# A change to a kernel

A Trainium2 kernel in raw Bass. Each change is traced through the code before it is run; then its result is given, and at the end why.

## The inputs

From the reference program:

~~~python
kernel_name = 'mk_flamingo_gated_d1_seqx_r4_95759a'
_drawn_inputs = setup_inputs
def setup_inputs(seed: int=0):
    np.random.seed(seed)
    _w = jnp.asarray
    def _rec_inputs():
        import jax
        import jax.numpy as jnp
        _rk = jax.random.key(seed)
        x = 7.22e-05 + 1 * jax.random.normal(jax.random.fold_in(_rk, 1), (16, 128, 512), jnp.float32)
        _lenS = 128 - jax.random.randint(jax.random.fold_in(_rk, 7), (16,), 0, max(1, 128 // 4) + 1, jnp.int32)
        _lenS2 = 128 - jax.random.randint(jax.random.fold_in(_rk, 8), (16,), 0, max(1, 128 // 4) + 1, jnp.int32)
        _ctx_2048P = jax.random.normal(jax.random.fold_in(_rk, 11), (16, 16, 512), jnp.float32)
        _ctx_2048c = jax.random.dirichlet(jax.random.fold_in(_rk, 511), 0.3 * jnp.ones((16,), jnp.float32), (16, 128))
        _ctx_2048t = jnp.einsum('bsk,bkd->bsd', _ctx_2048c, _ctx_2048P)
        _ctx_2048t = _ctx_2048t * jax.lax.rsqrt(jnp.mean(jnp.square(_ctx_2048t)) + 1e-12) * 0.953939
        ctx_2048 = 4.13588e-05 + 0.999923 * (_ctx_2048t + 0.3 * jax.random.normal(jax.random.fold_in(_rk, 611), (16, 128, 512), jnp.float32))
        _g = jax.random.normal(jax.random.fold_in(_rk, 9001), (2, 1), jnp.float32)
        _g = jnp.sign(_g) * jnp.maximum(jnp.abs(_g), 1.0) + (_g == 0) * 1.0
        g_xattn = _g[0]
        g_ffn = _g[1]
        return (x, ctx_2048, g_xattn, g_ffn)
    x, ctx_2048, g_xattn, g_ffn = _rec_inputs()
    def _L0_xattn_setup():
        import jax, jax.numpy as jnp
        import numpy as np
        N_HEAD = 8
        key = jax.random.key(seed)
        k1, k2, k3 = jax.random.split(key, 3)
        b, d, m = (4, 256, 512)
        c, n = (256, 512)
        q = jax.random.normal(k1, (b, d, m), dtype=jnp.float32)
        k = jax.random.normal(k2, (d // d * b, d, n), dtype=jnp.float32).reshape(b, d, n)
        v = jax.random.normal(k3, (b, c, n), dtype=jnp.float32)
        return {'q': q, 'k': k, 'v': v}
    _L0_xattn_all = _L0_xattn_setup()
    _L0_xattn_in = {k: v for k, v in _L0_xattn_all.items() if k in ()}
    del _L0_xattn_all
    def _L0_ffn_setup():
        import jax, jax.numpy as jnp
        import numpy as np
        B, S, H, E = (4, 512, 512, 8)
        key = jax.random.key(seed)
        k_x, k_wg, k_w, k_b = jax.random.split(key, 4)
        x = jax.random.normal(k_x, (B, S, H), dtype=jnp.float32)
        wg = jax.random.normal(k_wg, (H, E), dtype=jnp.float32) * (1.0 / np.sqrt(H))
        W = jax.random.normal(k_w, (E, H, H), dtype=jnp.float32) * (1.0 / np.sqrt(H))
        b = jax.random.normal(k_b, (E, H), dtype=jnp.float32) * 0.01
        return {'x': x, 'wg': wg, 'W': W, 'b': b}
    _L0_ffn_all = _L0_ffn_setup()
    _L0_ffn_in = {k: v for k, v in _L0_ffn_all.items() if k in ('wg', 'W', 'b')}
    del _L0_ffn_all
    return {'x': x, 'ctx_2048': ctx_2048, 'g_xattn': g_xattn, 'g_ffn': g_ffn, 'L0_ffn_wg': _L0_ffn_in['wg'], 'L0_ffn_W': _L0_ffn_in['W'], 'L0_ffn_b': _L0_ffn_in['b']}
def setup_inputs(seed=0):
    import zlib
    import numpy as np
    out = dict(_drawn_inputs(seed))
    spreads = {}
    factors = {'L0_ffn_b': 8.0}
    for name, (base, spread) in spreads.items():
        noise = np.random.default_rng([zlib.crc32(name.encode()), seed]).standard_normal(out[name].shape)
        drawn = base * np.exp(spread * noise) if base else spread * noise
        out[name] = jnp.asarray(drawn.astype(out[name].dtype))
    for name, factor in factors.items():
        out[name] = (out[name] * factor).astype(out[name].dtype)
    return out
~~~

## The kernel

This version passes the check below. Parts that the changes do not touch are left out, as marked.

~~~python
import concourse.bass as bass
from concourse import mybir
from contextlib import ExitStack
F32, BF16, I32, U32 = mybir.dt.float32, mybir.dt.bfloat16, mybir.dt.int32, mybir.dt.uint32
ALU = mybir.AluOpType
ACT = mybir.ActivationFunctionType
AX = mybir.AxisListType
NB, ROWS, DM = 16, 128, 512
NH, DH = 8, 16
NG, NJ = 2, 4
NC = DM // 128
STEPS = NG * NC
# ... lines 13 to 16 left out
KS = TERMS * DH
KA = 128
EPS = 1e-5
NE = 8
NT = NB * ROWS
CAP = NT
TILE, ENTRY = 128, 32
WIDE = 16
NSLOT = NT // TILE + NE - 1
GROUPS = ((0, 8), (8, 12), (12, 14), (14, 16))
ROUTED = (9, 13, 15, None)
RANKED = (10, 14, 15, None)
def full_tiles(batches):
    return -(-(batches * ROWS - (TILE - 1) * NE) // TILE)
PHASES = ((1, 0, full_tiles(12)), (2, full_tiles(12), full_tiles(14) - full_tiles(12)),
          (3, full_tiles(14), NSLOT - full_tiles(14)))
FIRST_LATE = PHASES[2][1]
NONE = 2 * NT
REC = 2 * DM
# ... lines 36 to 42 stand in the diff
           "t30", "t31", "t32", "t33", "t40", "t41", "t42", "turn0", "t43", "t50", "t51", "t52", "t53",
           "t60", "t61", "t62", "t63", "t70", "t71", "t72", "t73", "rows")
SLOT = {e: (1, 0, 2)[n % 3] for n, e in enumerate(ENTRIES)}
NUMBER = {name: n for n, name in enumerate(e for e in ENTRIES if e[0] == "t" and e[:4] != "turn")}
def holder(name, route, rows, rows_in_last):
    here = ENTRIES[:ENTRIES.index(name)]
    for e in reversed(here):
        if SLOT[e] == SLOT[name] and (e != "route" or route) and (e != "rows" or rows):
            return e, 0
    for e in reversed(ENTRIES):
        if SLOT[e] == SLOT[name] and e != "route" and (e != "rows" or rows_in_last):
            return e, RING_BATCH
def phase_of(s):
    return next(n for n, (_, first, slots) in enumerate(PHASES) if first <= s < first + slots)
class Batch:
    def __init__(self, i, p):
        self.i, self.p = i + p // 2, p % 2
        self.b = self.i * 2 + self.p
    def known(self, b):
        return isinstance(self.b, int) and self.b == b
    def plus(self, n):
        return Batch(self.i, self.p + n) if n >= 0 else Batch(self.i - 1, self.p + n + 2)
# ... lines 65 to 67 left out
    def add(self, op):
        op.then_inc(self.sem, 1)
        self.n += 1
    def settle(self):
        self.eng.wait_ge(self.sem, self.base + self.n)
def wait(eng, sem, value):
    if not isinstance(value, int) or value > 0:
        eng.wait_ge(sem, value)
def stand_alone(eng):
    eng.nop(nofuse=True)
# ... lines 78 to 83 left out
def build(nc, x_rows, x_perm, k_perm, v_t, w_t, wg_t, bias, g_attn, g_ffn, out):
    ctx = ExitStack()
    with ctx:
        def sb(name, shape, dt=F32):
            return ctx.enter_context(nc.sbuf_tensor(name, shape, dt))
        def sem(name):
            return ctx.enter_context(nc.semaphore(name))
        parts_dram = nc.dram_tensor("parts_dram", [NB, 2, NP, ROWS, DM], BF16, kind="Internal").ap()
        recs_dram = nc.dram_tensor("recs_dram", [NT, REC], F32, kind="Internal").ap()
        table_dram = nc.dram_tensor("table_dram", [NE * CAP, WIDE], I32, kind="Internal").ap()
# ... lines 94 to 96 left out
        earlier = sb("earlier", [128, 128], BF16)
# ... lines 98 to 106 left out
        minus = sb("minus", [128, 1])
# ... lines 108 to 112 left out
        none_i = sb("none_i", [128, 256], I32)
        wg_sb = sb("wg_sb", [128, NC, NE])
        w_sb = sb("w_sb", [128, NC, NE, DM])
# ... lines 116 to 181 left out
        ps_scores = ctx.enter_context(nc.psum_tensor("ps_scores", [128, 2, 2, DM], F32))
        ps_ring = ctx.enter_context(nc.psum_tensor("ps_ring", [128, 3, DM], F32))
# ... lines 184 to 187 left out
        table_set = sem("table_set")
# ... lines 189 to 192 left out
        w_loaded = sem("w_loaded")
# ... lines 194 to 198 left out
        pool_const = sem("pool_const")
# ... lines 200 to 211 left out
        ranks_full, ranks_taken = sem("ranks_full"), sem("ranks_taken")
        shift_ready = sem("shift_ready")
        scores_ready, exp_done, pv_done = sem("scores_ready"), sem("exp_done"), sem("pv_done")
        low_read, high_read = sem("low_read"), sem("high_read")
        low_turned, high_turned = sem("low_turned"), sem("high_turned")
        inverted, spread = sem("inverted"), sem("spread")
        recip_ready, x1_done = sem("recip_ready"), sem("x1_done")
# ... lines 219 to 230 left out
        rec_in = [sem(f"rec_in{r}") for r in range(NREC)]
        f_xt_full, f_xt_ready = sem("f_xt_full"), sem("f_xt_ready")
        y_full, y_ready = sem("y_full"), sem("y_ready")
        y_stored = [sem(f"y_stored{r}") for r in range(NREC)]
# ... lines 235 to 237 left out
        POOL_CONSTS = 15
        block = ctx.enter_context(nc.Block())
        rows_bank, route_bank, last_bank = ps_ring[:, SLOT["rows"]], ps_ring[:, SLOT["route"]], ps_ring[:, 1]
        def turned_bank(s):
            return ps_xt[:, s % 2] if s > 0 else ps_ring[:, 0]
# ... lines 243 to 259 left out
        def _(sp):
            def load_rows_keys(B):
                wait(sp, rest_ready, B.b * 2)
                if not isinstance(B.b, int):
                    stand_alone(sp)
                sp.dma_start(xp_in[:], x_perm[bass.ds(B.b, 1)].rearrange("o p m -> (o p) m")).then_inc(xk_in, 16)
                sp.dma_start(k_in[:], k_perm[bass.ds(B.b, 1)].rearrange("o p m -> (o p) m")).then_inc(xk_in, 16)
            def load_values(B):
                wait(sp, v_ready, B.b)
                if not isinstance(B.b, int):
                    stand_alone(sp)
                sp.dma_start(v_in[:].rearrange("p c g j d -> p (c g j d)"),
                             v_t[bass.ds(B.b, 1)].rearrange("o p m -> (o p) m")).then_inc(v_loaded, 16)
            def load_residual(B):
                wait(sp, low_added if not B.known(NB - 1) else x1_done, B.b)
                if not isinstance(B.b, int):
                    stand_alone(sp)
                sp.dma_start(x_in[:], x_rows[bass.ds(B.b, 1)].rearrange("o p m -> (o p) m")).then_inc(x_loaded, 16)
# ... lines 278 to 287 left out
            def load_stack(B, g):
                wait(sp, parts_out, B.b * 16)
                if not isinstance(B.b, int):
                    stand_alone(sp)
                wait(sp, scores_ready, B.b * (2 * STEPS) + (STEPS * (g + 1) - 4 * STEPS))
                if not isinstance(B.b, int):
                    stand_alone(sp)
# ... lines 295 to 299 left out
            def store_recips(B, g):
                wait(sp, recips_in[g], B.b * (16 * NJ))
                if not isinstance(B.b, int):
                    stand_alone(sp)
                sp.wait_ge(sums_inverted[g], B.b + 1)
                stand_alone(sp)
                sp.dma_start(recip_dram[g].rearrange("j (t c) -> (j t) c", c=DM // 32), sums[:, g]).then_inc(recips_out[g], 16)
            def spread_recips(B, g):
                wait(sp, (low_added, x1_done)[g], B.b)
                if not isinstance(B.b, int):
                    stand_alone(sp)
                sp.wait_ge(recips_out[g], B.b * 16 + 16)
                stand_alone(sp)
                for j in range(NJ):
                    at = 32 * j + g * DH
                    sp.dma_start(scale[at:at + DH, g], recip_dram[g, j].partition_broadcast(DH)).then_inc(recips_in[g], 16)
            def load_shift(B, g):
                sp.wait_ge(shift_ready, B.b * 2 + (g + 1))
                if not isinstance(B.b, int):
                    stand_alone(sp)
# ... lines 320 to 330 stand in the diff
                sp.dma_start(recs_dram[bass.ds(B.b * ROWS, ROWS)], rec[:, B.p]).then_inc(rec_out[B.p], 16)
            load_rows_keys(Batch(0, 0))
            sp.dma_start(gates[:, 0:1], g_attn.partition_broadcast(128)).then_inc(consts_in, 16)
# ... lines 334 to 350 left out
            for g in range(NG):
                load_stack(Batch(0, 1), g)
            load_values(Batch(0, 1))
# ... lines 354 to 375 stand in the diff
                if B.known(0):
                    sp.wait_ge(dve_const, DVE_CONSTS)
                if not isinstance(B.b, int) or B.b + 2 < NB:
                    load_stack(B.plus(2), 0)
                if not B.known(NB - 1):
                    load_shift(B.plus(1), 0)
                if not isinstance(B.b, int) or B.b + 4 < NB:
                    load_rows_keys(B.plus(4))
# ... lines 384 to 391 stand in the diff
                        for s in range(2):
# ... lines 393 to 402 stand in the diff
            for r in range(NREC):
                sp.wait_ge(y_stored[r], 16 * len(range(r, NSLOT, NREC)))
        @block.gpsimd
        def _(pool):
            chain = Chain(pool, pool_chain)
            steps = [lambda: nc.gpsimd.memset(identity[:], 0.0),
# ... lines 409 to 415 left out
                     lambda: nc.gpsimd.memset(minus[:], -1.0),
                     lambda: nc.gpsimd.iota(none_i[:], [[0, 256]], base=NONE, channel_multiplier=0),
# ... lines 418 to 423 left out
                     lambda: nc.gpsimd.iota(entries[:].rearrange("p b o -> p (b o)"), [[0, NB * WIDE]], base=0,
                                            channel_multiplier=0),
                     lambda: nc.gpsimd.iota(entries[:, :, 0], [[ROWS, NB]], base=0, channel_multiplier=1),
                     lambda: nc.gpsimd.iota(slot_tokens[:].rearrange("p q o -> p (q o)"), [[0, ENTRY * WIDE]], base=NONE,
# ... lines 428 to 430 left out
            assert len(steps) == POOL_CONSTS
            for n, step in enumerate(steps):
                step().then_inc(pool_const, 1)
                pool.wait_ge(pool_const, n + 1)
            def rstd(B, stats, mv, rs, done, scale):
                pool.wait_ge(stats, B.b + 1)
                stand_alone(pool)
                chain.add(nc.gpsimd.tensor_scalar(rs[:, 0:1], mv[:, 1:2], EPS, scale, ALU.add, ALU.mult))
# ... lines 439 to 447 stand in the diff
            def rstd2(B):
                wait(pool, xn2_ready, B.b)
                rstd(B, ln2_stats, mv2, rs2, ln2_rstd, 1.0)
            def copy_values(B):
                pool.wait_ge(v_loaded, B.b * 16 + 16)
                wait(pool, pv_done, (B.b - 1) * STEPS)
                stand_alone(pool)
                chain.add(nc.gpsimd.tensor_copy(v_ones[:, B.p, :, 0, :, 0:DH], v_in[:, :, 0]))
                nc.gpsimd.tensor_copy(v_ones[:, B.p, :, 1, :, DH:2 * DH], v_in[:, :, 1]).then_inc(v_ready, 1)
            def rests(B):
                for n, (s, src) in enumerate(((1, k_in), (0, qn))):
                    pool.wait_ge(high_cast, B.b * 2 + (n + 1))
                    wait(pool, low_ready, B.b * 2)
                    nc.gpsimd.tensor_tensor(resid[:, s], src[:], parts[:, s, 0], ALU.subtract).then_inc(rest_ready, 1)
            def lows(B):
# ... lines 463 to 466 left out
                pool.dma_start(parts_dram[bass.ds(B.b, 1)].rearrange("o s t p m -> p (o s t) m"),
                               parts[:].rearrange("p s t m -> p (s t) m")).then_inc(parts_out, 16)
            def add_low(B):
                pool.wait_ge(low_read, B.b + 1)
                stand_alone(pool)
                pool.wait_ge(recips_in[0], B.b * (16 * NJ) + 16 * NJ)
                stand_alone(pool)
                wait(pool, rec_out[B.p], B.i * 16)
                if not isinstance(B.b, int):
                    stand_alone(pool)
                chain.add(nc.gpsimd.tensor_tensor(rec[:, B.p, DM:2 * DM], low_num[:], scale[:, 0], ALU.mult))
# ... lines 478 to 481 left out
            def add_high(B):
                pool.wait_ge(high_read, B.b + 1)
# ... lines 484 to 523 left out
            def spread_sums(B, g):
                pool.wait_ge(inverted, (B.b - TURNED) * 2 + (g + 1))
                if g == 0:
                    wait(pool, recip_ready, B.b - TURNED)
                to = 0 if g == 0 else DH
                nc.gpsimd.tensor_copy(recip_turned[:].rearrange("p (t c) -> p t c", c=32)[:, :, to:to + DH],
                                      recip[:, g].unsqueeze(2).to_broadcast([128, DM // 32, DH])).then_inc(spread, 1)
            def read_slots(phase):
                if phase > 0:
                    pool.wait_ge(cols_ready, phase)
                    chain.add(nc.gpsimd.iota(slot_tokens[:, :, 0], [[0, ENTRY]], base=NONE, channel_multiplier=0))
                    chain.settle()
                pool.wait_ge(slots_ready, phase + 1)
                pool.wait_ge(table_out, 16 * GROUPS[PHASES[phase][0]][1])
                pool.indirect_dma_start(slot_tokens[:].rearrange("p q o -> p (q o)"), None, table_blocks,
                                        bass.IndirectOffsetOnAxis(ap=slot_block[:, 0:1], axis=0),
                                        bounds_check=NE * CAP // ENTRY - 1, oob_is_err=False).then_inc(tokens_in, 16)
# ... lines 541 to 543 left out
            def gather(s):
                phase, r = phase_of(s), s % NREC
                wait(pool, y_ready, s - (NREC - 1))
                group, first, _ = PHASES[phase]
# ... lines 548 to 551 left out
            def scatter(s):
                phase, r = phase_of(s), s % NREC
                col = s - PHASES[phase][1]
                pool.wait_ge(y_ready, s + 1)
                pool.indirect_dma_start(out, bass.IndirectOffsetOnAxis(ap=token_cols[:, phase, col:col + 1], axis=0),
                                        y_out[r], None,
                                        bounds_check=NT - 1, oob_is_err=False).then_inc(y_stored[r], 16)
# ... lines 559 to 573 left out
            def end(B):
# ... lines 575 to 577 left out
                read_slots(0)
# ... lines 579 to 581 left out
                for s in range(NREC):
                    gather(s)
                number_places(2)
# ... lines 585 to 591 stand in the diff
                split_maxima(B, 1)
                load_shift(B, 1)
                if prep:
                    rstd1(B.plus(3))
                if B.known(RANKED[1]):
# ... lines 597 to 610 left out
                if B.known(RANKED[0]):
                    pool.wait_ge(table_set, 16)
                    number_places(0)
                if isinstance(B.b, int) and RANKED[0] <= B.b < RANKED[0] + 3:
                    first = 3 * (B.b - RANKED[0])
                    store_tokens(first, min(first + 3, GROUPS[0][1]))
                if not by_transfer(B):
                    spread_sums(B, 0)
# ... lines 619 to 628 stand in the diff
                if s + NREC == FIRST_LATE:
# ... lines 630 to 640 stand in the diff
                act.wait_ge(ln1_rstd, B.b + 1)
                wait(act, rest_ready, B.b * 2)
                nc.scalar.activation(qn[:], xp_in[:], ACT.Identity, bias=rs1[:, 2:3], scale=rs1[:, 1:2]).then_inc(qn_ready, 1)
            def norm2(B):
                act.wait_ge(ln2_rstd, B.b + 1)
                nc.scalar.activation(rec[:, B.p, 0:DM], rec[:, B.p, DM:2 * DM], ACT.Identity, bias=rs2[:, 2:3],
                                     scale=rs2[:, 1:2]).then_inc(xn2_ready, 1)
# ... lines 648 to 650 left out
            def cast_high(B, s):
                src, ready, value = ((qn, qn_ready, B.b + 1), (k_in, xk_in, B.b * 32 + 32))[s]
                act.wait_ge(ready, value)
                wait(act, parts_out, B.b * 16 - 16)
                if B.known(1):
# ... lines 656 to 661 left out
            def read_low(B):
                act.wait_ge(pv_done, B.b * STEPS + NC)
                wait(act, low_added, B.b)
                nc.scalar.mul(low_num[:], ps_pv[:], (low_gate if by_transfer(B) else low_only)[:]).then_inc(low_read, 1)
            def read_high(B):
                act.wait_ge(pv_done, B.b * STEPS + STEPS)
                wait(act, x1_done, B.b)
                nc.scalar.mul(high_num[:], last_bank if B.known(NB - 1) else ps_pv[:], (high_gate if by_transfer(B) else high_only)[:]).then_inc(high_read, 1)
            def exp_gates(group):
                first, end = GROUPS[group]
                act.wait_ge(top_ready, group + 1)
                nc.scalar.activation(gate_exp[:, first:end], below_top[:, first:end], ACT.Exp).then_inc(gate_summed, 1)
            def evacuate(s, bank):
                act.wait_ge(f_xt_full, s + 1)
                wait(act, y_full, s - 1)
                nc.scalar.copy(f_xt[:, s % 2].rearrange("p c n -> p (c n)"), bank).then_inc(f_xt_ready, 1)
            def take_maxima(B, g):
                act.wait_ge(turned_full, turned(B, g))
                stand_alone(act)
                wait(act, shift_in[g], B.b * 48)
                if not isinstance(B.b, int):
                    stand_alone(act)
                nc.scalar.copy(shift[:, g], ps_ring[0:NJ * NC, SLOT[("turn0", "turn1")[g]], 0:128]).then_inc(turned_taken, 1)
            def take_low_sums(B):
                act.wait_ge(low_read, B.b + 1)
                stand_alone(act)
                act.dma_start(sums[:, 0], low_num[DH:128:32].rearrange("j (t c) -> j t c", c=DM // 32)).then_inc(sums_in[0], 16)
            def take_high_sums(B, rows):
                if 0 in rows:
                    act.wait_ge(high_read, B.b + 1)
                    stand_alone(act)
# ... lines 693 to 695 left out
            def exps(B, k, between=None):
                for jp in range(2):
                    if jp == 1 and between:
                        between()
                    act.wait_ge(scores_ready, B.b * (2 * STEPS) + (2 * k + jp + 1))
                    if jp == 0:
                        wait(act, pv_done, B.b * STEPS + (k - 1))
# ... lines 703 to 717 left out
            def emit(B, prev, prev2, nxt, prep):
                end = B.known(NB - 1)
                for k in range(STEPS):
# ... lines 721 to 747 left out
                    for group in range(2):
                        if k == 2 and B.known(ROUTED[group]):
# ... lines 750 to 752 left out
                    if k == 5 and end:
                        norm2(B.plus(-1))
                    if k == 7 and prev:
                        take_rows(B.plus(-1))
            rounds(act, emit)
# ... lines 758 to 767 stand in the diff
        def _(dve):
            chain = Chain(dve, dve_chain)
            first_steps = [lambda: nc.vector.memset(stacks[KS:KA, 0].rearrange("p s g j m -> p (s g j m)"), 0.0)]
            steps = [lambda: nc.vector.memset(low_half[:], 0.0)]
            steps += [lambda j=j: nc.vector.memset(low_half[32 * j:32 * j + DH], 1.0) for j in range(NJ)]
            steps += [lambda: nc.vector.tensor_scalar(high_half[:], low_half[:], -1.0, 1.0, ALU.mult, ALU.add),
# ... lines 774 to 778 left out
            steps += [lambda: nc.vector.tensor_scalar(low_gate[:], low_half[:], gates[:, 2:3], None, ALU.mult),
                      lambda: nc.vector.tensor_scalar(high_gate[:], high_half[:], gates[:, 2:3], None, ALU.mult),
# ... lines 781 to 786 left out
            def set_constants(steps, first):
                for n, step in enumerate(steps):
                    step().then_inc(dve_const, 1)
                    dve.wait_ge(dve_const, first + n + 1)
            def maximum(base, k, c):
# ... lines 792 to 794 left out
                nc.vector.tensor_reduce(neg_max[:, g, j, c:c + 1], ps_ring[:, SLOT[tile]], AX.X, ALU.max,
                                        negate=True).then_inc(ring_free, 1)
            def take_first_maxima():
                dve.wait_ge(turned_full, 1)
                nc.vector.tensor_copy(shift[:, 0], ps_ring[0:NJ * NC, 0, 0:128]).then_inc(turned_taken, 1)
# ... lines 800 to 802 left out
            def mean1(B):
                chain.settle()
                stand_alone(dve)
                nc.vector.bn_aggr(mv1[:], st1[:]).then_inc(ln1_stats, 1)
            def read_last_low(B):
                dve.wait_ge(pv_done, B.b * STEPS + NC)
                dve.wait_ge(x1_done, B.b)
                nc.vector.tensor_scalar(low_num[:], ps_pv[:], low_only[:], None, ALU.mult).then_inc(low_read, 1)
            def invert_taken(B, g):
                of = 16 * (1, NJ)[g]
# ... lines 813 to 819 stand in the diff
            def invert_sums(B, g):
                dve.wait_ge((low_turned, high_turned)[g], B.b - TURNED + 1)
                wait(dve, spread, (B.b - TURNED) * 2 + (g - 1))
                at = DH if g == 0 else 0
                nc.vector.reciprocal(recip[:, g], den_turned[:, g].rearrange("p (t c) -> p t c", c=32)[:, :, at]
                                     ).then_inc(inverted, 1)
            def turn_back(B):
                dve.wait_ge(spread, (B.b - TURNED) * 2 + 2)
                wait(dve, x1_done, B.b)
# ... lines 829 to 832 left out
            def mean2(B):
                chain.settle()
                stand_alone(dve)
                nc.vector.bn_aggr(mv2[:], st2[:]).then_inc(ln2_stats, 1)
            def take_logits(B):
                dve.wait_ge(logits_full, B.b + 1)
                for group in range(2):
                    if B.known(RANKED[group] - 2):
                        dve.wait_ge(ranks_full, group + 1)
                nc.vector.tensor_copy(logits[:, bass.ds(B.b, 1)].rearrange("p o e -> p (o e)"),
                                      route_bank[:, 0:NE]).then_inc(logits_taken, 1)
            def wide(ap, n, e):
                return ap.unsqueeze(2).to_broadcast([128, n, e])
            def each(ap, n):
                return ap.unsqueeze(1).to_broadcast([128, n, NE])
            def find_experts(group):
                first, end = GROUPS[group]
# ... lines 850 to 863 left out
            def take_ranks(group, bank):
                first, end = GROUPS[group]
# ... lines 866 to 870 left out
                nc.vector.tensor_tensor(count[:], count[:], bank[:, n * NE:(n + 1) * NE], ALU.add).then_inc(ranks_taken, 1)
            def find_places(group):
                of = slice(*GROUPS[group])
                dve.wait_ge(ranks_taken, group + 1)
# ... lines 875 to 877 left out
            def find_gates(group):
# ... lines 879 to 884 left out
                nc.vector.tensor_scalar(entries[:, of, 1].bitcast(F32), gate_inv[:, of], gates[:, 3:4], None,
                                        ALU.mult).then_inc(gates_found, 1)
# ... lines 887 to 904 left out
            def find_blocks(phase):
# ... lines 906 to 917 left out
                wait(dve, tokens_in, 16 * phase)
                nc.vector.scalar_tensor_tensor(slot_block[:], slot_f[:, 1:2], float(TILE // ENTRY), part[:], ALU.mult,
                                               ALU.add).then_inc(slots_ready, 1)
            def name_experts(phase):
                chain.add(nc.vector.reduce_sum(slot_f[:, 0:1], passed[:], AX.X))
                chain.settle()
                chain.add(nc.vector.tensor_scalar(expert_wide[:], slot_f[:, 0:1].to_broadcast([128, 32]), float(NE - 1),
                                                  None, ALU.min))
                chain.settle()
                chain.add(nc.vector.transpose(expert_cols[:], expert_wide[:]))
                chain.settle()
                nc.vector.tensor_copy(slot_expert[:, phase], expert_cols[:]).then_inc(expert_ready, 1)
            def take_tiles(phase):
                chain.add(nc.vector.tensor_tensor(skip[:], tiles[:], ends[:], ALU.subtract))
                chain.settle()
                chain.add(nc.vector.tensor_scalar(skip[:], skip[:], float(PHASES[phase][2]), 0.0, ALU.add, ALU.max))
                chain.settle()
                chain.add(nc.vector.tensor_tensor(skip[:], skip[:], tiles[:], ALU.min))
                chain.settle()
                chain.add(nc.vector.tensor_tensor(taken[:, 0:NE], taken[:, 0:NE], skip[:], ALU.add))
                chain.settle()
            def take_columns(phase):
                dve.wait_ge(tokens_in, 16 * (phase + 1))
                chain.add(nc.vector.transpose(token_cols[:, phase], slot_tokens[:, :, 0]))
                chain.settle()
                nc.vector.transpose(gate_cols[:, phase], slot_tokens[:, :, 1].bitcast(F32)).then_inc(cols_ready, 1)
            def add_bias(s):
                phase, r = phase_of(s), s % NREC
                col = s - PHASES[phase][1]
                if col == 0:
                    dve.wait_ge(expert_ready, phase + 1)
                if s == 0:
                    dve.wait_ge(bias_in, 16 * 4)
                e = nc.vector.value_load(slot_expert[0:1, phase, col:col + 1], min_val=0, max_val=NE - 1)
                dve.wait_ge(rec_in[r], 16 * (s // NREC + 1))
                chain.add(nc.vector.scalar_tensor_tensor(
                    recs_in[r][:, DM:2 * DM], biases.rearrange("p (e n) -> p e n", e=NE)[:, bass.ds(e, 1)]
                    .rearrange("p o n -> p (o n)"), gate_cols[:, phase, col:col + 1], recs_in[r][:, DM:2 * DM],
                    ALU.mult, ALU.add))
            def combine(s, bank):
# ... lines 958 to 961 left out
                wait(dve, y_stored[r], s // NREC * 16)
                nc.vector.scalar_tensor_tensor(y_out[r], bank, gate_cols[:, phase, col:col + 1],
                                               recs_in[r][:, DM:2 * DM], ALU.mult, ALU.add).then_inc(y_ready, 1)
# ... lines 965 to 983 left out
            dve.wait_ge(pool_const, POOL_CONSTS)
# ... lines 985 to 995 left out
            def add_attention(B):
                dve.wait_ge(high_read, B.b + 1)
                chain.add(nc.vector.tensor_tensor(num[:], low_num[:], high_num[:], ALU.add))
                chain.settle()
                dve.wait_ge(recip_ready, B.b - TURNED + 1)
                dve.wait_ge(x_loaded, B.b * 16 + 16)
                dve.wait_ge(rec_out[B.p], B.i * 16)
                chain.add(nc.vector.tensor_tensor(num[:], num[:], den[:], ALU.mult))
# ... lines 1004 to 1007 left out
            def end(B):
# ... lines 1009 to 1012 left out
                take_logits(B.plus(-2))
# ... lines 1014 to 1016 left out
                take_columns(0)
                take_ranks(2, ps_ring[:, 0, RANK_AT:])
# ... lines 1019 to 1021 left out
                take_tiles(0)
                count_tiles(1)
                read_last_low(B)
# ... lines 1025 to 1032 stand in the diff
                base = ring_base(B)
                for k in range(STEPS):
                    for c in range(NC):
                        at = k, c
                        maximum(base, k, c)
                        if prep and at == (0, 3):
                            stats1(B.plus(3))
                        if prev2 and at == (0, 3):
                            take_logits(B.plus(-2))
                        for group in range(2):
                            if B.known(RANKED[group]) and at == (0, 3):
                                take_ranks(group, route_bank[:, RANK_AT:])
                        if prep and at == (0, 3):
                            mean1(B.plus(3))
                        if prev:
                            attended = B.plus(-1)
                            if at == (2, 0):
                                invert_taken(attended, 1)
                            if at == (5, 2):
                                stats2(attended)
                            if at == (5, 3):
                                mean2(attended)
                        if by_transfer(B):
                            if at == (6, 3):
                                invert_taken(B, 0)
                        else:
                            if at == (4, 3):
                                turn_sums(B, 0)
                            if at == (7, 1):
                                invert_sums(B, 0)
                        for group in range(2):
                            if B.known(ROUTED[group]) and at == (1, 1):
                                find_experts(group)
                            if B.known(RANKED[group]) and at == (1, 1):
                                find_places(group)
                            if B.known(RANKED[group]) and at == (1, 3):
                                find_gates(group)
            rounds(dve, emit, lambda: (chain, chain.n, DVE_BATCH))
# ... lines 1071 to 1097 stand in the diff
                held, ago = holder(name, prev2, prev, prev2)
                if held == "rows":
                    pe.wait_ge(rows_taken, B.b - 1)
                elif held == "route":
                    pe.wait_ge(logits_taken, B.b - 1)
                    for group in range(2):
                        if B.known(RANKED[group]):
                            pe.wait_ge(ranks_taken, group + 1)
                elif held == "turn1":
                    wait(pe, turned_taken, turned(B.plus(-1) if ago else B, 1))
                elif held == "turn0":
                    wait(pe, turned_taken, turned(B if ago else B.plus(1), 0))
                else:
                    wait(pe, ring_free, ring_base(B) + (NUMBER[held] + 1 - ago))
            def scores_for_max(B, prev, prev2, k, chunks):
# ... lines 1113 to 1116 left out
                for c in chunks:
                    tile = f"t{k}{c}"
                    take_slot(B, tile, prev, prev2)
                    nc.tensor.matmul(ps_ring[:, SLOT[tile]], q_stack[0:KS, into.p, g, j, c * 128:(c + 1) * 128],
                                     k_stack[0:KS, into.p, g, j], start=True, stop=True).then_inc(ring_full, 1)
            def turn_maxima(g, slot):
                nc.tensor.transpose(ps_ring[0:NJ * NC, slot, 0:128], neg_max[:, g].rearrange("p j c -> p (j c)"),
                                    identity[:]).then_inc(turned_full, 1)
            def scores(B, k, jp):
# ... lines 1126 to 1132 left out
                wait(pe, exp_done, B.b * (2 * STEPS) + (2 * k + jp - 1))
                for j in (2 * jp, 2 * jp + 1):
                    last = nc.tensor.matmul(ps_scores[:, jp, j % 2], k_stack[0:KA, B.p, g, j, c * 128:(c + 1) * 128],
                                            q_stack[0:KA, B.p, g, j], start=True, stop=True)
                last.then_inc(scores_ready, 1)
            def values(B, k):
                g, c = divmod(k, NC)
                pe.wait_ge(exp_done, B.b * (2 * STEPS) + (2 * k + 2))
                if k == 0:
                    pe.wait_ge(v_ready, B.b + 1)
                if c == 0:
                    if g == 0:
                        wait(pe, high_read, B.b)
                        if B.known(NB - 1):
                            pe.wait_ge(high_turned, B.b - TURNED)
                    elif B.known(NB - 1):
                        pe.wait_ge(turned_taken, turned(B, 1))
                    else:
                        pe.wait_ge(low_read, B.b + 1)
                        if not by_transfer(B):
                            pe.wait_ge(low_turned, B.b - TURNED + 1)
                into = last_bank if B.known(NB - 1) and g == 1 else ps_pv
                for j in range(NJ):
                    last = nc.tensor.matmul(into[32 * j:32 * j + 32], v_ones[:, B.p, c, g, j], probs[:, k % 2, j],
                                            start=c == 0, stop=c == NC - 1)
                last.then_inc(pv_done, 1)
            def turn_rows(B):
                pe.wait_ge(xn2_ready, B.b + 1)
                if isinstance(B.b, int) and B.b > RANKED[1] - 1:
                    pe.wait_ge(logits_taken, B.b)
                for c in range(NC):
                    last = nc.tensor.transpose(rows_bank[:, c * 128:(c + 1) * 128], rec[:, B.p, c * 128:(c + 1) * 128],
                                               identity[:])
                last.then_inc(rows_full, 1)
            def route(B):
                pe.wait_ge(rows_taken, B.b + 1)
                if isinstance(B.b, int) and B.b > RANKED[1] - 2:
                    pe.wait_ge(logits_taken, B.b)
                for c in range(NC):
                    last = nc.tensor.matmul(route_bank[:, 0:NE], xt[:, c], wg_sb[:, c], start=c == 0, stop=c == NC - 1)
                last.then_inc(logits_full, 1)
            def rank(group, bank):
                first, end = GROUPS[group]
                n = end - first
                pe.wait_ge(onehot_ready, group + 1)
                wait(pe, ranks_taken, group)
                for b in range(n):
                    nc.tensor.matmul(bank[:, n * NE:(n + 1) * NE], ones_bf[:], onehot[:, first + b], start=b == 0,
                                     stop=b == n - 1)
                nc.tensor.matmul(bank[:, 0:n * NE], earlier[:], onehot[:, first:end].rearrange("p b e -> p (b e)"),
                                 start=True, stop=False)
                for b in range(n - 1):
                    last = nc.tensor.matmul(bank[:, (b + 1) * NE:n * NE].rearrange("p (b e) -> p b e", e=NE), ones_bf[:],
                                            onehot[:, first + b:first + b + 1].to_broadcast([128, n - 1 - b, NE]),
                                            start=False, stop=b == n - 2)
                last.then_inc(ranks_full, 1)
            def turn_slot(s, bank):
                pe.wait_ge(rec_in[s % NREC], 16 * (s // NREC + 1))
                for c in range(NC):
# ... lines 1192 to 1198 stand in the diff
                if col == 0:
                    pe.wait_ge(expert_ready, phase + 1)
                e = nc.tensor.value_load(slot_expert[0:1, phase, col:col + 1], min_val=0, max_val=NE - 1)
# ... lines 1202 to 1209 stand in the diff
                last.then_inc(y_full, 1)
            pe.wait_ge(pool_const, POOL_CONSTS)
            pe.wait_ge(dve_const, STACK_CONSTS)
            pe.wait_ge(consts_in, 16 * 3)
            for n in range(START_PAIRS):
# ... lines 1215 to 1218 left out
                wait(pe, start_free, n - 1)
                for c in (2 * h, 2 * h + 1):
                    last = nc.tensor.matmul(ps_scores[:, n % 2, c % 2], q_stack[0:KS, 0, g, j, c * 128:(c + 1) * 128],
                                            k_stack[0:KS, 0, g, j], start=True, stop=True)
                last.then_inc(start_full, 1)
# ... lines 1224 to 1226 left out
            def emit(B, prev, prev2, nxt, prep):
                for k in range(STEPS):
# ... lines 1229 to 1232 left out
                    if k == 1 and not nxt:
                        route(B.plus(-2))
                    if nxt:
                        scores_for_max(B, prev, prev2, k, (1, 2))
                    if k == 0:
                        if B.known(0):
                            pe.wait_ge(start_free, START_PAIRS)
                        wait(pe, ring_free, ring_base(B) + (NUMBER["t00"] + 1 if nxt else 0))
# ... lines 1241 to 1246 left out
                    elif prev:
                        values(B.plus(-1), STEPS - 1)
                    if k == 3 and B.known(RANKED[2]):
                        pe.wait_ge(ring_free, ring_base(B))
                        rank(2, ps_ring[:, 0, RANK_AT:])
                    if nxt:
                        scores_for_max(B, prev, prev2, k, (3,))
                    if k == 7 and prev:
# ... lines 1255 to 1263 stand in the diff
                        for group in range(2):
                            if B.known(RANKED[group]):
                                rank(group, route_bank[:, RANK_AT:])
            pe.wait_ge(dve_const, DVE_CONSTS)
# ... lines 1268 to 1293 stand in the diff
    from concourse import mybir as mb
    from concourse.bass_utils import run_bass_kernel_spmd as run
    x = np.ascontiguousarray(x)
# ... lines 1297 to 1299 left out
    arrays = {
# ... lines 1301 to 1304 left out
        "w_t": np.asarray(L0_ffn_W).transpose(2, 0, 1).reshape(NC, 128, NE * DM).transpose(1, 0, 2)
# ... lines 1306 to 1319 left out
~~~

## The check

Each version is built for the chip and then run in the instruction-level simulator with its race detector on. The run must end, and the outputs must be finite and agree with the reference within bounds. A version can fail by a data race, a semaphore race, a deadlock, NaN or inf, wrong values, a read of memory that it has not written, or a refusal by the build. The simulator fills memory that was never written with NaN and refuses most reads of bytes that still belong to an earlier tile.

## Change 1, to the kernel above

~~~diff
--- before.py
+++ after.py
@@ -36,7 +36,7 @@
 NREC = 4
 MAGIC = 1.5 * 2.0 ** 23
 RING_BATCH = 32
-DVE_BATCH, POOL_BATCH = 2, 15
+DVE_BATCH, POOL_BATCH = 2, 13
 TURNED = 14
 RANK_AT = 64
 ENTRIES = ("t00", "t01", "t02", "turn1", "t03", "route", "t10", "t11", "t12", "t13", "t20", "t21", "t22", "t23",
@@ -320,11 +320,14 @@
                 for t in range(NP):
                     sp.dma_start(q_stack[KS + t:KS + t + 1, B.p, g].rearrange("o j (c m) -> o (j c) m", c=NC),
                                  shift_parts[:, g, t]).then_inc(shift_in[g], 16)
-            def load_weights(first, pieces):
+            def load_weight(B):
                 n = NC * NE * DM // NB
-                for piece in range(first, first + pieces):
-                    sp.dma_start(w_sb[:].rearrange("p c e n -> p (c e n)")[:, piece * n:(piece + 1) * n], w_t[piece]
-                                 ).then_inc(w_loaded, 16)
+                sp.dma_start(w_sb[:].rearrange("p c e n -> p (c e n)")[:, bass.ds(B.b * n, n)],
+                             w_t[bass.ds(B.b, 1)].rearrange("o p n -> (o p) n")).then_inc(w_loaded, 16)
+            def clear_table():
+                sp.wait_ge(pool_const, POOL_CONSTS)
+                sp.dma_start(table_dram.rearrange("(k h p) o -> k h (p o)", h=WIDE // 2, p=256 // WIDE),
+                             none_i[:].unsqueeze(1).to_broadcast([128, WIDE // 2, 256])).then_inc(table_set, 16)
             def store_record(B):
                 sp.wait_ge(xn2_ready, B.b + 1)
                 stand_alone(sp)
@@ -354,22 +357,19 @@
             sp.wait_ge(pads_in, 16)
             load_shift(Batch(0, 0), 0)
             load_rows_keys(Batch(1, 1))
+            clear_table()
+            load_weight(Batch(0, 0))
             def emit(B, prev, prev2, nxt, prep):
                 if prev and nxt:
                     load_stack(B.plus(1), 1)
                 if prev and by_transfer(B.plus(-1)):
                     store_recips(B.plus(-1), 1)
+                    load_weight(B)
                     spread_recips(B.plus(-1), 1)
+                elif B.known(NB - 1):
+                    load_weight(B)
                 if prev and nxt:
                     load_values(B.plus(1))
-                if B.known(NB - 4):
-                    load_weights(0, 2)
-                if B.known(NB - 3):
-                    load_weights(2, 2)
-                if B.known(NB - 2):
-                    load_weights(6, 4)
-                if B.known(NB - 1):
-                    load_weights(10, 6)
                 if prev2:
                     store_record(B.plus(-2))
                 load_residual(B)
@@ -384,8 +384,6 @@
                 if by_transfer(B):
                     store_recips(B, 0)
                     spread_recips(B, 0)
-                if B.known(NB - 3):
-                    load_weights(4, 2)
                 if B.known(NB - 2):
                     for g in range(NG):
                         sp.wait_ge(scores_ready, B.b * (2 * STEPS) + STEPS * (g + 1))
@@ -393,10 +391,6 @@
                             at = (s * NG + g) * 2 * DM
                             sp.dma_start(biases[:, at:at + 2 * DM], bias[at:at + 2 * DM].partition_broadcast(128)
                                          ).then_inc(bias_in, 16)
-                if B.known(1):
-                    sp.wait_ge(pool_const, POOL_CONSTS)
-                    sp.dma_start(table_dram.rearrange("(k h p) o -> k h (p o)", h=WIDE // 2, p=256 // WIDE),
-                                 none_i[:].unsqueeze(1).to_broadcast([128, WIDE // 2, 256])).then_inc(table_set, 16)
             rounds(sp, emit)
             store_record(Batch(7, 0))
             store_record(Batch(7, 1))
@@ -439,9 +433,8 @@
                 chain.settle()
                 chain.add(nc.gpsimd.tensor_tensor(rs[:, 1:2], rs[:, 0:1], power[:], ALU.pow))
                 chain.settle()
-                chain.add(nc.gpsimd.tensor_tensor(rs[:, 0:1], rs[:, 1:2], mv[:, 0:1], ALU.mult))
-                chain.settle()
-                nc.gpsimd.tensor_tensor(rs[:, 2:3], rs[:, 0:1], minus[:], ALU.mult).then_inc(done, 1)
+                stand_alone(pool)
+                nc.gpsimd.tensor_scalar(rs[:, 2:3], rs[:, 1:2], mv[:, 0:1], -1.0, ALU.mult, ALU.mult).then_inc(done, 1)
             def rstd1(B):
                 wait(pool, qn_ready, B.b)
                 rstd(B, ln1_stats, mv1, rs1, ln1_rstd, float(DH))
@@ -585,7 +578,6 @@
                 store_tokens(*GROUPS[2])
                 spread_sums(B, 0)
                 spread_sums(B, 1)
-                read_slots(1)
             def emit(B, prev, prev2, nxt, prep):
                 if B.known(NB - 1):
                     return end(B)
@@ -619,10 +611,14 @@
             rounds(pool, emit, lambda: (chain, chain.n, POOL_BATCH))
             last = Batch(7, 1)
             rstd2(last)
+            read_slots(1)
             for s in range(NSLOT):
+                first = s + NREC in (PHASES[1][1], FIRST_LATE)
                 if s == 2:
                     number_places(3)
                     store_tokens(*GROUPS[3])
+                if first:
+                    scatter(s)
                 if s + NREC == PHASES[1][1]:
                     pool.wait_ge(cols_ready, 2)
                     records_stored(GROUPS[2][1])
@@ -630,11 +626,11 @@
                     pool.wait_ge(cols_ready, 3)
                     records_stored(NB)
                 if s + NREC < NSLOT:
-                    wait(pool, y_ready, s + 1)
                     gather(s + NREC)
+                if not first:
+                    scatter(s)
                 if s == 2:
                     read_slots(2)
-                scatter(s)
         @block.scalar
         def _(act):
             def norm1(B):
@@ -758,10 +754,10 @@
             for s in range(NSLOT):
                 if s == 1:
                     read_high(Batch(7, 1))
+                if s == 2:
+                    norm2(Batch(7, 1))
                 if s == 3:
-                    norm2(Batch(7, 1))
                     take_rows(Batch(7, 1))
-                if s == 4:
                     exp_gates(3)
                 evacuate(s, turned_bank(s))
         @block.vector
@@ -813,7 +809,10 @@
                 dve.wait_ge(sums_in[g], B.b * of + of)
                 nc.vector.reciprocal(sums[:, g], sums[:, g]).then_inc(sums_inverted[g], 1)
             def turn_sums(B, g):
-                dve.wait_ge((low_read, high_read)[g], B.b + 1)
+                if B.known(NB - 1) and g == 1:
+                    dve.wait_ge(pv_done, NB * STEPS)
+                else:
+                    dve.wait_ge((low_read, high_read)[g], B.b + 1)
                 if B.known(TURNED):
                     dve.wait_ge((low_added, x1_done)[g], TURNED)
                 nc.vector.transpose(den_turned[:, g], last_bank if B.known(NB - 1) and g == 1 else ps_pv[:]).then_inc((low_turned, high_turned)[g], 1)
@@ -1025,8 +1024,6 @@
                 turn_sums(B, 0)
                 find_blocks(1)
                 invert_sums(B, 0)
-                name_experts(1)
-                take_tiles(1)
             def emit(B, prev, prev2, nxt, prep):
                 if B.known(NB - 1):
                     return end(B)
@@ -1071,27 +1068,31 @@
             last = Batch(7, 1)
             turn_sums(last, 1)
             invert_sums(last, 1)
+            add_bias(0)
+            take_logits(last.plus(-1))
             turn_back(last)
             add_attention(last)
-            take_logits(last.plus(-1))
-            take_columns(1)
-            add_bias(0)
             for s in range(NSLOT):
                 if s == 2:
                     take_logits(last)
                     find_experts(3)
                     find_gates(3)
+                    take_columns(1)
                     take_ranks(3, ps_ring[:, 0, RANK_AT:])
                     find_places(3)
+                    add_bias(2)
+                if s == 3:
                     count_tiles(2)
                     find_blocks(2)
-                if s == 3:
                     name_experts(2)
                 if s == 4:
                     take_columns(2)
                 combine(s, ps_y[:, s % 2])
-                if s + 1 < NSLOT:
+                if s + 1 < NSLOT and s != 1:
                     add_bias(s + 1)
+                if s == 0:
+                    name_experts(1)
+                    take_tiles(1)
         @block.tensor
         def _(pe):
             def take_slot(B, name, prev, prev2):
@@ -1192,7 +1193,7 @@
                     last = nc.tensor.transpose(bank[:, c * 128:(c + 1) * 128], recs_in[s % NREC][:, c * 128:(c + 1) * 128],
                                                identity[:])
                 last.then_inc(f_xt_full, 1)
-            def expert(s, between=None, at=2):
+            def expert(s, between):
                 phase = phase_of(s)
                 col = s - PHASES[phase][1]
                 bank = ps_y[:, s % 2]
@@ -1202,8 +1203,8 @@
                 wait(pe, y_ready, s - 1)
                 pe.wait_ge(f_xt_ready, s + 1)
                 for c in range(NC):
-                    if c == at and between:
-                        between()
+                    if c in between:
+                        between[c]()
                     last = nc.tensor.matmul(bank, f_xt[:, s % 2, c],
                                             w_sb[:, c, bass.ds(e, 1)].rearrange("p o n -> p (o n)"),
                                             start=c == 0, stop=c == NC - 1)
@@ -1255,9 +1256,6 @@
                         if nxt:
                             take_slot(B, "rows", prev, prev2)
                         turn_rows(B.plus(-1))
-                    if k == 7 and B.known(NB - 1):
-                        pe.wait_ge(ranks_taken, 3)
-                        turn_slot(0, turned_bank(0))
                     if k == 0 and prev2 and nxt:
                         take_slot(B, "route", prev, prev2)
                         route(B.plus(-2))
@@ -1268,26 +1266,25 @@
             rounds(pe, emit)
             last = Batch(7, 1)
             values(last, STEPS - 1)
+            pe.wait_ge(ranks_taken, 3)
+            turn_slot(0, turned_bank(0))
+            route(last.plus(-1))
             pe.wait_ge(w_loaded, 16 * NB)
-            turn_slot(1, turned_bank(1))
             def turn_next(s):
-                wait(pe, f_xt_ready, s)
-                turn_slot(s + 1, turned_bank(s + 1))
+                if s + 1 < NSLOT:
+                    wait(pe, f_xt_ready, s)
+                    turn_slot(s + 1, turned_bank(s + 1))
+            def rank_and_turn(s):
+                rank(3, ps_ring[:, 0, RANK_AT:])
+                turn_next(s)
             for s in range(NSLOT):
                 if s == 1:
-                    route(last.plus(-1))
-                if 0 < s and s + 1 < NSLOT and s + 1 != FIRST_LATE:
-                    turn_next(s)
-                if s == 2:
+                    expert(s, {2: lambda: turn_next(1), 3: lambda: turn_rows(last)})
+                elif s == 2:
                     route(last)
-                if s == 1:
-                    expert(s, lambda: turn_rows(last), 3)
-                elif s == 2:
-                    expert(s, lambda: rank(3, ps_ring[:, 0, RANK_AT:]))
-                elif s + 1 == FIRST_LATE:
-                    expert(s, lambda: turn_next(FIRST_LATE - 1))
+                    expert(s, {2: lambda: rank_and_turn(2)})
                 else:
-                    expert(s)
+                    expert(s, {2: lambda: turn_next(s)})
 def kernel(x, ctx_2048, g_xattn, g_ffn, L0_ffn_wg, L0_ffn_W, L0_ffn_b):
     import numpy as np
     import concourse.bacc as bacc
~~~

### Trace

1. The diff in order.
- `POOL_BATCH` 15→13.
- `load_weights` becomes `load_weight(B)`, one piece per batch into `w_sb`, counted by `w_loaded`. `clear_table` moves ahead of the loop (`none_i`, `table_dram`, `table_set`).
- `rstd` folds two ops into one `tensor_scalar`.
- Pool: `read_slots(1)` leaves `end`; `scatter` precedes `gather` at two slots; one `y_ready` wait is removed.
- ACT: `norm2` and `exp_gates(3)` run one slot earlier.
- DVE: `turn_sums(last,1)` waits on `pv_done`; tail calls are reordered.
- PE: `turn_slot(0)`, `route(14)` and the later `turn_slot` calls move.

2. Weights. n = 4·8·512/16 = 1024. Piece 0 is loaded before the loop. `if prev and by_transfer(B.plus(-1))` covers B = 1..14 if `by_transfer` means b < 14; its line is left out, but `TURNED = 14` and `B.b - TURNED` agree. B = 15 takes the `elif`. That makes 16 pieces and 256 increments, equal to `pe.wait_ge(w_loaded, 16 * NB)`. The wait needs the full sum, so shared increments are harmless. `w_sb` has its own `sb(...)`; whether a left-out view borrows it early is not visible.

3. `clear_table` waits for all of `pool_const`, which covers the iota of `none_i`. The pool still waits `table_set, 16` at batch 10. An earlier clear only widens the gap.

4. `rstd`. Chain adds fall from 3 to 2 per call. With `rstd1` and `rstd2` each batch, that is 15−2 = 13, the new constant. The new op computes rs1·mean·(−1), the same value as before. The pow is settled before it, and `[P,1]` plus an immediate is legal. It is also the last reader of `mv` and carries `done`, so anyone waiting on ln_rstd is behind that read. `minus` is still set, and the constants stay at 15.

5. Phases. full_tiles(12) = ceil(520/128) = 5, full_tiles(14) = ceil(776/128) = 7, NSLOT = 23. `PHASES` start at 0, 5 and 7. The pool's `first` is true at s = 1 and s = 3. `gather(s+4)` waits `y_ready` at (s+4)−3 = s+1, exactly the removed wait.

6. Is there a cycle around slot 1? PE expert(0) issues `turn_slot(1)` at c = 2, where the f_xt_ready wait is 0. ACT does evacuate(0), `read_high(15)`, evacuate(1) (f_xt_full 2), then `norm2(15)`. That needs `rstd2(15)`, which the pool runs before `read_slots(1)`, and it needs DVE `add_attention(15)`, which needs high_read 16, already given. The code feeding `ln2_stats` for the last batch is not printed. PE `turn_rows(15)` at c = 3 of expert(1) then gets xn2_ready 16. Its logits_taken 15 comes from `take_logits(14)`, fed by the moved `route(14)`. No cycle.

7. Slot 2. ACT evacuate(2) needs f_xt_full 3 (c = 2 of expert 1) and y_full 1. Then `take_rows(15)` allows `route(15)`, and DVE `take_logits(15)` and `find_experts(3)` follow. `exp_gates(3)` now comes before evacuate(3), so `find_gates(3)` proceeds. `take_columns(1)` needs tokens_in 32 from `read_slots(1)`, issued before the pool loop; its cols_ready 1 and slots_ready 2 come from DVE `end`. `take_ranks(3)` needs PE expert(2) at c = 2: f_xt_ready 3 is evacuate(2), y_ready 1 is combine(0). `turn_slot(3)` comes after `rank` and reads recs_in[3], gathered in `end`. This closes.

8. Pool at s = 1: y_ready 2, then cols_ready 2 from DVE s = 2, which does not need gather(5). At s = 2: places and gates from DVE before combine(2), then scatter(2), then `read_slots(2)`. Its slots_ready 3 is DVE s = 3, after combine(2). DVE s = 4 `take_columns(2)` gets tokens_in 48. At s = 3 cols_ready 3 arrives and gather(7) feeds `turn_slot(7)` inside expert(6). No hang.

9. `add_bias`: slot 0 before the loop, 1 after combine(0), 2 before combine(2), 3 onward as usual. Each runs once. `name_experts(1)` and `take_tiles(1)` after combine(0) use `passed`, `tiles` and `ends` from `count_tiles(1)`; the next `count_tiles(2)` is at s = 3. `expert_ready` 2 is first needed at slot 5.

10. Banks. Entry numbers: route 5, rows 35, both slot 2; turn0 and turn1 slot 1. `route(14)` writes bank 2 after rows_taken 15. `turn_slot(0)` writes bank 0 after ranks_taken 3. `rank(3)` writes bank 0 after expert(0) waited f_xt_ready 1. For `ps_xt`, turn_next(s) waits f_xt_ready s, so slot s−1 of the same parity is evacuated. An interleaved transpose goes to another bank than `ps_y`, so its bit clearing leaves the accumulation alone. If `ps_xt` and `ps_y` share `ps_scores`, all their writes follow values(15,7), whose exp_done 256 closes the old reads.

11. `turn_sums(last, 1)`. DVE reads `last_bank` (ring bank 1) after `pv_done` 128; ACT `read_high(15)` reads the same bank after `pv_done` 128 and x1_done 15. Does anything order the two? Previously high_read 16 did; now nothing does. The data is complete for both, both only read, and bank 1 has no later PE write. The Trainium skill's PSUM page says two engines reading one bank and quadrant at once do collide on silicon. In time, ACT must first wait for the four transposes of `turn_slot(0)` and then copy 512 columns in evacuate(0), while DVE can start its transpose at `pv_done`. The reads probably miss each other, unless DVE arrives late from its `end` work. Whether a detector of conflicting accesses counts two reads is not settled by the printed code.

12. Did the old high_read also protect `den_turned[:, 1]`? Its batch-14 reader is `invert_sums(14,1)` on DVE, and `add_attention` waits recip_ready, which lies behind spread and inverted. The calls for batch 14 are partly left out, but that chain closes it.

13. Weighing. Counts, waits and slot order all close. The riskiest new access is the unordered read pair on bank 1; as data it closes with `dve.wait_ge(pv_done, NB * STEPS)`, and as a bank conflict it stays possible. The forecast is a pass, with a bank-conflict report as the main alternative.

Verdict before the run: it passes the check (chance of passing: 69 in 100).

### Result

The version failed with a data race.

~~~text
PsumBankConflict: PSUM bank conflict (core 0): Activation READ(ps_ring) and the earlier DVE READ(ps_ring) both use PSUM bank 5, partitions 0-31, and nothing orders them: the earlier instruction is DVE instruction #723 and engine Activation is only synchronized with DVE instructions through #693.
Prior Instruction I-4863 : DVE StreamTranspose wait:S[pv_done]>=128 out=[dt.float32@scale_set+512:[[1024, 128], [1, 512]]] in=[dt.float32@ps_ring_set+512:[[1536, 128], [1, 512]]]  update:S[high_turned]++1
Current Instruction I-3429 : ACT Activation wait:S[x1_done]>=15 out=[dt.float32@high_num_set:[[512, 128], [1, 512]]] in=[dt.float32@ps_ring_set+512:[[1536, 128], [1, 512]], 0, dt.float32@high_only_set:[[1, 128], [1, 1]], 0] func=ActivationFunctionType.Identity  update:S[high_read]++1
~~~

## Trying a fix

Step 11 of the trace found this fault. PSUM bank 5 is `last_bank`: I-4863 is `turn_sums(last, 1)`, now gated only by `pv_done` 128, and I-3429 is `read_high(15)`, whose printed wait is `x1_done` 15. Nothing orders the two reads.

~~~diff
--- before.py
+++ after.py
@@ -662,4 +662,6 @@
             def read_high(B):
                 act.wait_ge(pv_done, B.b * STEPS + STEPS)
+                if B.known(NB - 1):
+                    act.wait_ge(high_turned, NB - TURNED)
                 wait(act, x1_done, B.b)
                 nc.scalar.mul(high_num[:], last_bank if B.known(NB - 1) else ps_pv[:], (high_gate if by_transfer(B) else high_only)[:]).then_inc(high_read, 1)
~~~

`high_turned` reaches 16 - 14 = 2 when DVE finishes the transpose, so ACT reads bank 5 afterwards and the early transpose stays. The risk is a cycle, but `turn_sums(last, 1)` waits on `pv_done` 128 alone and stands before every DVE call that needs `high_read` 16. Both increments come from DVE in order, so the count is safe. A later hidden fault remains possible, since the first run may have stopped before the tail. Chance of passing: 83 in 100.

The patched version passed the check.

The run confirms that the DVE-first order closes the bank conflict and that no other fault shows in the check; the patched version was not run on a chip. Some lines of DVE's `end`, which runs before the transpose, are left out, so the argument against a cycle rests partly on lines that are not printed; that the run ended bears it out. The patch cures the fault: one wait orders the reads and keeps the transpose free of `high_read`. It gives up ACT's freedom to read before that transpose. The old `high_read` wait in `turn_sums` is the other place, at the price of that line of the change.

## Why change 1 failed

The deciding rule is the Trainium skill's PSUM page: two engines must not access one bank and quadrant at once, reads against reads included. Before the change, DVE's wait for `high_read` at `B.b + 1` protected these lines by placing the transpose after ACT's read.

By the same page, overlapping reads on a chip raise `PSUM_COLLISION` and mostly return wrong data. Whether these two would overlap in time was not run. ACT's `evacuate(0)` stands before its read but does not order that read against DVE's transpose.

The trace in hindsight. Step 11 found the exact pair and wrote "Previously high_read 16 did; now nothing does", then left open "Whether a detector of conflicting accesses counts two reads". The printed code did not settle that, but the PSUM page, readable before the run, includes a ScalarE read with a VectorE read, and the result shows that the check reports such a pair as a data race. The step turned to likely timing ("The reads probably miss each other"), which is no ordering. Tracing the waits ahead of the two reads was enough, since neither engine had waited, directly or through another engine, for the other's read.

Step 13 then wrote "Counts, waits and slot order all close", which is false of the waits, since none orders this pair, and it weighed the bank conflict as merely possible. Its phrase "as data it closes with `dve.wait_ge(pv_done, NB * STEPS)`" covers only the matmul's writes, while the bank rule is separate. The recounted figures hold: 13 for `POOL_BATCH`, 256 for `w_loaded`, phases at 0, 5 and 7, and 23 slots.

To carry over. When a wait on another engine's PSUM read is replaced by a wait on the producer, check that the two readers of that bank and quadrant are still ordered. Finished data and expected timing do not order two reads.
